# A change to a kernel

A Trainium2 kernel in raw Bass. Each change is traced through the code before it is run; then its result is given, and at the end why.

## The inputs

From the reference program:

~~~python
kernel_name = 'mk_gnn_resnorm_d2_gnn_r8_6d0a05'
~~~

The reference program's inputs, by name, type and shape:

~~~text
x: float32 [50000, 16]
src: int32 [850000]
dst: int32 [850000]
edge_type_6: int32 [850000]
edge_type_8: int32 [850000]
L0_gnn_W: float32 [5, 8, 8]
L0_gnn_Bv: float32 [5, 8]
L1_gnn_W1: float32 [8, 16, 16]
L1_gnn_root1: float32 [16, 16]
L1_gnn_b1: float32 [16]
L1_gnn_W2: float32 [8, 16, 16]
L1_gnn_root2: float32 [16, 16]
L1_gnn_b2: float32 [16]
~~~

## The kernel

This version passes the check below. Parts that the changes do not touch are left out, as marked.

~~~python
import concourse.bass as bass
from concourse import mybir
from contextlib import ExitStack
F32 = mybir.dt.float32
BF16 = mybir.dt.bfloat16
U16 = mybir.dt.uint16
I16 = mybir.dt.int16
I32 = mybir.dt.int32
ALU = mybir.AluOpType
ACT = mybir.ActivationFunctionType
AX = mybir.AxisListType
P = 128
FEAT = 16
NODES1 = 50000
EDGES = 850000
CH = 8
NODES0 = NODES1 // CH
ROW0 = CH * FEAT
TYPES0 = 5
RELS = 8
EPS = 1e-5
TILES = 6656
LISTS = P
PER = TILES // LISTS
COLS = PER * P
LAST_VALID = EDGES - (LISTS - 1) * COLS
FULL_TILES = EDGES // P
WINS = -(-NODES1 // P)
STEPS = 7040
SPAN_BITS = 6
SPAN = 1 << SPAN_BITS
SPANS = STEPS // SPAN
GROUP = 8
GROUPS = STEPS // GROUP
RING = 13
RTILES = RING * SPAN
TURNS = TILES // RTILES
HOLD = -(-(WINS - 1 + SPAN - 1) // SPAN)
ACC_WINS = 400
WINS0 = -(-NODES0 // P)
TAIL0 = NODES0 - (WINS0 - 1) * P
SPAN0 = 32
RING0 = 4
RTILES0 = RING0 * SPAN0
BLOCKS0 = TILES // SPAN0
PER_ROUND = 8
TILE_ROUNDS = BLOCKS0 // PER_ROUND
ROUNDS = -(-(FULL_TILES + WINS0) // (SPAN0 * PER_ROUND))
GATES = 220
PARTS = 4
TPW = 7
SETS = WINS0 // TPW
CHUNK = TPW * CH
assert TILES == TURNS * RTILES and TILES * P >= EDGES and STEPS >= FULL_TILES + WINS
assert STEPS - (WINS - 1) <= TILES and ACC_WINS >= WINS - 1 + GROUP and WINS0 == SETS * TPW
assert ROUNDS * PER_ROUND <= GATES and HOLD + 1 < RING and RING0 >= 3
class Steps:
    def __init__(self, eng, sem, done=0):
        self.eng, self.sem, self.n, self.done = eng, sem, 0, done
    def __call__(self, ins):
        ins.then_inc(self.sem, 1)
        self.n += 1
    def wait(self):
        self.eng.wait_ge(self.sem, self.done + self.n)
class Scope:
    def __init__(self, nc, ctx, prefix):
        self.nc, self.ctx, self.prefix = nc, ctx, prefix
        self.sems = []
        ctx.callback(self.clear)
    def clear(self):
        if self.sems:
            self.nc.clear_and_free_semaphores(self.sems)
            self.nc.all_engine_barrier()
    def sb(self, name, shape, dt=F32):
        return self.ctx.enter_context(self.nc.sbuf_tensor(f"{self.prefix}_{name}", shape, dt))
    def ps(self, name, shape):
        return self.ctx.enter_context(self.nc.psum_tensor(f"{self.prefix}_{name}", shape, F32))
    def sem(self, name):
        self.sems.append(self.nc.alloc_semaphore(name=f"{self.prefix}_{name}"))
        return self.sems[-1]
    def block(self):
        return self.ctx.enter_context(self.nc.Block())
def fetch(pool, out, table, idx, count, landed):
    for j in range(count):
        pool.indirect_dma_start(out=out[:, j, :], out_offset=None, in_=table,
                                in_offset=bass.IndirectOffsetOnAxis(ap=idx[:, j:j + 1], axis=0)).then_inc(landed, 16)
def load_x(eng, env, x_sb, landed):
    eng.dma_start(x_sb[:, 0:WINS0 - 1, :], env.x[0:(WINS0 - 1) * P * CH, :]
                  .rearrange("(t n o) b -> n t (o b)", n=P, o=CH)).then_inc(landed, 16)
    eng.dma_start(x_sb[0:TAIL0, WINS0 - 1, :], env.x[(WINS0 - 1) * P * CH:NODES1, :]
                  .rearrange("(n o) b -> n (o b)", o=CH)).then_inc(landed, 16)
LIST_PARTS = ((0, 112), (112, 127))
def load_list(eng, to, frm, landed):
    for a, z in LIST_PARTS:
        eng.dma_start(to[a:z, :], frm[a * COLS:z * COLS].rearrange("(p c) -> p c", c=COLS)).then_inc(landed, 16)
    eng.dma_start(to[LISTS - 1:LISTS, 0:LAST_VALID],
                  frm[(LISTS - 1) * COLS:EDGES].rearrange("(p c) -> p c", p=1)).then_inc(landed, 16)
def stage_edges(nc, env):
    width = TYPES0 * ROW0
    with ExitStack() as ctx:
        s = Scope(nc, ctx, "ed")
        src = s.sb("src", [P, COLS], I32)
        typ6 = s.sb("typ6", [P, COLS], I32)
        typ8 = s.sb("typ8", [P, COLS], I32)
        flat = s.sb("flat", [P, COLS])
        x_sb = s.sb("x_sb", [P, WINS0, ROW0])
# ... lines 107 to 135 left out
        got = s.sb("got", [P, SPAN // PARTS, P], I32)
        pad = s.sb("pad", [16, (TILES * P - EDGES) // 16], I32)
        turn_ps = [s.ps(f"turn_ps{b}", [P, 512]) for b in range(2)]
        mul_ps = s.ps("mul_ps", [P, 2, 512])
        bend_ps = s.ps("bend_ps", [P, 512])
        wide_ps = [s.ps(f"wide_ps{b}", [P, 4, P]) for b in range(2)]
        small_in, x_in, last_in, src_in, type6_in, type8_in, dst_stored, padded, iotas = map(s.sem, (
            "small_in", "x_in", "last_in", "src_in", "type6_in", "type8_in", "dst_stored", "padded", "iotas"))
        mix_ready, staged, turned, back, multiplied, read_out, step = map(s.sem, (
            "mix_ready", "staged", "turned", "back", "multiplied", "read_out", "step"))
        below_ready, bend_ready, steps_ready, tables_ready, tables_out, tables_back = map(s.sem, (
            "below_ready", "bend_ready", "steps_ready", "tables_ready", "tables_out", "tables_back"))
        got_in, got_ready, got_turned, got_used = [s.sem(f"got_in{b}") for b in range(PARTS)], s.sem("got_ready"), s.sem(
            "got_turned"), s.sem("got_used")
        idx0_ready, idx1_ready, wide_turned, wide_read, idx_out = map(s.sem, (
            "idx0_ready", "idx1_ready", "wide_turned", "wide_read", "idx_out"))
        stored = [s.sem(f"stored{b}") for b in range(2)]
        block = s.block()
        table0 = env.table0.rearrange("(n r) f -> n (r f)", n=NODES0)
        batches = PER // 4
        half, part = SPAN // 2, SPAN // PARTS
        @block.sync
        def _(sp):
            sp.wait_ge(padded, 1)
            strided = env.dst[0:FULL_TILES * P].rearrange("(t q) -> t q", q=P)[:, P - 1:P]
            for a, z in LIST_PARTS:
                sp.dma_start(last_i[a:z, :], strided[a * PER:z * PER, :].rearrange("(p k) q -> p (k q)", k=PER)
                             ).then_inc(last_in, 16)
            left = FULL_TILES - (LISTS - 1) * PER
            sp.dma_start(last_i[LISTS - 1:LISTS, 0:left], strided[(LISTS - 1) * PER:, :].rearrange(
                "(p k) q -> p (k q)", k=left)).then_inc(last_in, 16)
            sp.wait_ge(padded, 2)
            load_x(sp, env, x_sb, x_in)
            sp.dma_start(env.dst_d[0:EDGES].rearrange("(a b) -> a b", a=2000),
                         env.dst.rearrange("(a b) -> a b", a=2000)).then_inc(dst_stored, 16)
            sp.dma_start(env.dst_d[EDGES:].rearrange("(a b) -> a b", a=16), pad[:, :]).then_inc(dst_stored, 16)
            sp.dma_start(env.gate_t[0:1, 0:BLOCKS0], env.dst[0:(BLOCKS0 - 1) * SPAN0 * P + 1]
                         [0::SPAN0 * P].rearrange("(a k) -> a k", a=1)).then_inc(dst_stored, 16)
            sp.wait_ge(padded, 5)
            load_list(sp, src, env.src, src_in)
            load_list(sp, typ6, env.type6, type6_in)
            load_list(sp, typ8, env.type8, type8_in)
            for t in range(WINS0):
                rows = TAIL0 if t == WINS0 - 1 else P
                sp.wait_ge(read_out, t + 1)
                sp.dma_start(table0[t * P:t * P + rows, :], out[0:rows, t % 2, :]).then_inc(stored[t % 2], 16)
            sp.wait_ge(tables_ready, 1)
            for to, frm in ((env.step_d, step_v), (env.step0_d, step_v0)):
                sp.dma_start(to.rearrange("(p j) -> p j", j=SPAN), frm[0:SPANS, :]).then_inc(tables_out, 16)
            for to, frm in ((env.first_d, first_w), (env.first0_d, first_w0)):
                sp.dma_start(to.rearrange("(p j) -> p j", j=SPAN // GROUP), frm[0:SPANS, :]).then_inc(tables_out, 16)
            sp.dma_start(env.gate_d.rearrange("(p j) -> p j", j=2), gate_w[0:SPANS, :]).then_inc(tables_out, 16)
            sp.dma_start(env.need_d.rearrange("(p j) -> p j", j=1), need[0:SPANS, :]).then_inc(tables_out, 16)
            sp.wait_ge(tables_out, 96)
            for to, frm in ((env.steps, env.step_d), (env.steps0, env.step0_d), (env.firsts, env.first_d),
                            (env.firsts0, env.first0_d), (env.gate_w, env.gate_d), (env.needs, env.need_d)):
                sp.dma_start(to[:, :], frm.rearrange("(a k) -> a k", a=1)).then_inc(tables_back, 16)
            sp.wait_ge(wide_read, batches)
            sp.dma_start(env.idx0_d, typ6[:, :]).then_inc(idx_out, 16)
            sp.wait_ge(wide_read, 2 * batches)
            sp.dma_start(env.idx1_d, typ8[:, :]).then_inc(idx_out, 16)
            sp.wait_ge(idx_out, 32)
            sp.wait_ge(tables_back, 96)
            sp.wait_ge(dst_stored, 48)
            for b in range(2):
                sp.wait_ge(stored[b], 16 * ((WINS0 + 1 - b) // 2))
        @block.gpsimd
        def _(pool):
            nc.gpsimd.iota(win_id[:, :], pattern=[[1, WINS]], base=0, channel_multiplier=0,
                           allow_small_or_imprecise_dtypes=True).then_inc(iotas, 1)
            nc.gpsimd.iota(step_id[:, :], pattern=[[1, SPAN]], base=0, channel_multiplier=SPAN,
                           allow_small_or_imprecise_dtypes=True).then_inc(iotas, 1)
            nc.gpsimd.iota(env.lane_id[:, :], pattern=[[1, P]], base=0, channel_multiplier=0,
                           allow_small_or_imprecise_dtypes=True).then_inc(iotas, 1)
            nc.gpsimd.iota(env.rel_id[:, :], pattern=[[1, RELS]], base=0, channel_multiplier=0,
                           allow_small_or_imprecise_dtypes=True).then_inc(iotas, 1)
            pool.wait_ge(steps_ready, 1)
            pool.wait_ge(dst_stored, 48)
            rows = env.dst_d.rearrange("(t q) -> t q", q=P)
            for b in range(PARTS):
                if b:
                    pool.wait_ge(got_turned, b * part // 4)
                fetch(pool, got[0:SPANS], rows, step_i[0:SPANS, b * part:(b + 1) * part], part, got_in[b])
        @block.scalar
        def _(act):
            for i in range(CH):
                act.dma_start(rep[i * FEAT:(i + 1) * FEAT, :],
                              env.w0[i:i + 1, :].to_broadcast([FEAT, TYPES0 * CH])).then_inc(small_in, 16)
            act.dma_start(bias_in[:, :], env.b0.rearrange("(a t) o -> a (t o)", a=1)).then_inc(small_in, 16)
            act.dma_start(env.ident[:, :], env.eye).then_inc(small_in, 16)
            act.wait_ge(x_in, 32)
            def stage(t):
                if t > 1:
                    act.wait_ge(turned, t - 1)
                nc.scalar.copy(xt[:, t % 2, :], x_sb[:, t, :]).then_inc(staged, 1)
            stage(0)
            for t in range(WINS0):
                if t + 1 < WINS0:
                    stage(t + 1)
                act.wait_ge(turned, t + 1)
                if t > 1:
                    act.wait_ge(multiplied, t - 1)
                nc.scalar.copy(x_turned[:, t % 2, :], turn_ps[t % 2][:, 0:P]).then_inc(back, 1)
                act.wait_ge(multiplied, t + 1)
                if t > 1:
                    act.wait_ge(stored[t % 2], 16 * (t // 2))
                nc.scalar.copy(out[:, t % 2, 0:512], mul_ps[:, 0, :])
                nc.scalar.copy(out[:, t % 2, 512:width], mul_ps[:, 1, 0:width - 512]).then_inc(read_out, 1)
            def turned_lists(to, done):
                view = to[:, :].rearrange("q (p k) -> q k p", k=PER)
                for n in range(batches):
                    act.wait_ge(wide_turned, done + n + 1)
                    nc.scalar.copy(view[:, 4 * n:4 * n + 4, :], wide_ps[n % 2][:, :, :]).then_inc(wide_read, 1)
            act.wait_ge(idx0_ready, 1)
            turned_lists(typ6, 0)
            by_step = env.local[:, :].rearrange("e (p j) -> e j p", j=SPAN)
            for n in range(SPAN // 4):
                act.wait_ge(got_turned, n + 1)
                nc.scalar.copy(by_step[:, 4 * n:4 * n + 4, :], turn_ps[n % 2][:, :].rearrange(
                    "e (j p) -> e j p", j=4)[:, :, 0:SPANS]).then_inc(got_used, 1)
            act.wait_ge(idx1_ready, 1)
            turned_lists(typ8, batches)
        @block.tensor
        def _(pe):
            pe.wait_ge(small_in, 16 * (CH + 2))
            pe.wait_ge(below_ready, 1)
            nc.tensor.matmul(bend_ps[:, 0:WINS], ones[:, :], below[:, :], start=True, stop=True
                             ).then_inc(bend_ready, 1)
            pe.wait_ge(mix_ready, 1)
            def turn(t):
                pe.wait_ge(staged, t + 1)
                if t > 1:
                    pe.wait_ge(back, t - 1)
                nc.tensor.transpose(turn_ps[t % 2][:, 0:P], xt[:, t % 2, :], env.ident[:, :]).then_inc(turned, 1)
            turn(0)
            for t in range(WINS0):
                if t + 1 < WINS0:
                    turn(t + 1)
                pe.wait_ge(back, t + 1)
                if t:
                    pe.wait_ge(read_out, t)
                for k, (a, z) in enumerate(((0, 512), (512, width))):
                    nc.tensor.matmul(mul_ps[:, k, 0:z - a], x_turned[:, t % 2, :], mix[:, a:z], start=True, stop=False)
                    last = nc.tensor.matmul(mul_ps[:, k, 0:z - a], one_row[:, :], bias_row[:, a:z],
                                            start=False, stop=True)
                last.then_inc(multiplied, 1)
            def turn_lists(ready, done):
                pe.wait_ge(ready, 1)
                for n in range(batches):
                    if done + n > 1:
                        pe.wait_ge(wide_read, done + n - 1)
                    for j in range(4):
                        k = 4 * n + j
                        last = nc.tensor.transpose(wide_ps[n % 2][:, j, :], flat[:, k * P:(k + 1) * P], env.ident[:, :])
                    last.then_inc(wide_turned, 1)
            turn_lists(idx0_ready, 0)
            pe.wait_ge(back, WINS0)
            for n in range(SPAN // 4):
                if n % (part // 4) == 0:
                    pe.wait_ge(got_ready, n // (part // 4) + 1)
                if n > 1:
                    pe.wait_ge(got_used, n - 1)
                for j in range(4):
                    k = (4 * n + j) % part
                    last = nc.tensor.transpose(turn_ps[n % 2][:, j * P:j * P + SPANS],
                                               got[0:SPANS, k, :].bitcast(F32), env.ident[0:SPANS, 0:SPANS])
                last.then_inc(got_turned, 1)
            turn_lists(idx1_ready, batches)
        @block.vector
        def _(dve):
            st = Steps(dve, step)
            nc.vector.memset(last_i[:, :], NODES1).then_inc(padded, 1)
            nc.vector.memset(x_sb[:, WINS0 - 1, :], 0.0)
            nc.vector.memset(pad[:, :], NODES1)
            nc.vector.memset(env.gate_t[:, :], NODES1).then_inc(padded, 1)
            nc.vector.memset(src[:, LAST_VALID:], 0).then_inc(padded, 1)
            nc.vector.memset(typ6[:, LAST_VALID:], 0).then_inc(padded, 1)
            nc.vector.memset(typ8[:, LAST_VALID:], 0).then_inc(padded, 1)
            nc.vector.memset(one_row[:, :], 1.0)
            st(nc.vector.memset(ones[:, :], 1.0))
# ... lines 316 to 322 left out
            for a, z in ((0, 256), (256, WINS)):
# ... lines 324 to 329 left out
                st.wait()
            dve.sem_inc(below_ready, 1)
            dve.wait_ge(small_in, 16 * (CH + 2))
            st(nc.vector.tensor_reduce(lane[:, :], env.ident[:, :].rearrange("p (o b) -> p b o", b=FEAT),
# ... lines 334 to 340 left out
            st.wait()
            dve.sem_inc(mix_ready, 1)
            dve.wait_ge(bend_ready, 1)
            st(nc.vector.tensor_tensor(bend[:, :], bend_ps[:, 0:WINS], win_id[:, :], ALU.add))
            st.wait()
            lasts = WINS - 1
            for b in range(2):
                view = cmp[:, 0:half * lasts].rearrange("p (j w) -> p j w", w=lasts)
                st(nc.vector.tensor_tensor(view, bend[:, 0:lasts].unsqueeze(1).to_broadcast([P, half, lasts]),
                                           step_id[:, b * half:(b + 1) * half].unsqueeze(2)
                                           .to_broadcast([P, half, lasts]), ALU.is_lt))
                st.wait()
                st(nc.vector.tensor_reduce(step_w[:, b * half:(b + 1) * half], view, AX.X, ALU.add))
                st.wait()
            st(nc.vector.tensor_tensor(step_t[:, :], step_id[:, :], step_w[:, :], ALU.subtract))
            st.wait()
            st(nc.vector.tensor_copy(step_i[:, :], step_t[:, :]))
            st.wait()
            dve.sem_inc(steps_ready, 1)
            grouped = step_w[:, :].rearrange("p (g j) -> p g j", j=GROUP)
            st(nc.vector.tensor_tensor(step_c[:, :].rearrange("p (g j) -> p g j", j=GROUP), grouped,
# ... lines 362 to 409 left out
def stage_sum0(nc, env):
    with ExitStack() as ctx:
        s = Scope(nc, ctx, "s0")
        rows = s.sb("rows", [P, RTILES0, ROW0])
        idx = s.sb("idx", [P, RING0, SPAN0], I32)
# ... lines 415 to 418 left out
        start, free, hot_ready, multiplied, added = map(s.sem, ("start", "free", "hot_ready", "multiplied", "added"))
        idx_in = [s.sem(f"idx_in{b}") for b in range(RING0)]
        landed = [s.sem(f"landed{b}") for b in range(RING0)]
# ... lines 422 to 425 left out
            def load(k):
                return eng.value_load(gate[0:1, bass.ds(k, 1)])
# ... lines 428 to 435 left out
        def _(sp):
            def body(b, turn, k):
                sp.wait_ge(free, k + 1)
                sp.dma_start(idx[:, b, :], env.idx0_d[:, bass.ds(k * SPAN0, SPAN0)]).then_inc(idx_in[b], 16)
            each_block(sp, env.gate_t, NODES0, TILE_ROUNDS, body)
        @block.gpsimd
        def _(pool):
            pool.wait_ge(start, 1)
            def body(b, turn, k):
                pool.wait_ge(idx_in[b], (turn + 1) * 16)
                pool.sem_inc(claimed, 1)
                fetch(pool, rows[:, b * SPAN0:(b + 1) * SPAN0], env.table0, idx[:, b], SPAN0, landed[b])
            each_block(pool, env.gate_t, NODES0, TILE_ROUNDS, body)
        @block.tensor
        def _(pe):
            pe.wait_ge(start, 1)
            pe.sem_inc(free, 2)
            def body(b, turn, k):
                with pe.If(pe.value_load(env.gate_t[0:1, bass.ds(k, 1)]) < NODES0):
                    pe.wait_ge(landed[b], (turn + 1) * (16 * SPAN0))
                for g in range(per):
                    _, where = nc.values_load_multi_w_load_instructions(
                        env.steps0[0:1, bass.ds(k * SPAN0 + g * GROUP, GROUP)], engines=[pe.engine],
                        min_val=0, max_val=RTILES0 * GROUP - 1)
                    pe.wait_ge(hot_ready, k * per + g + 1)
                    pe.wait_ge(added, k * per + g + 1)
                    for c in range(2):
                        nc.tensor.matmul(ps[g % 2][:, c * 512:(c + 1) * 512], zero[:, 0:P], zero[:, :],
                                         start=True, stop=False, skip_group_check=True)
                    for j, v in enumerate(where):
                        last = nc.tensor.matmul(ps[g % 2][:, bass.ds((v % GROUP) * ROW0, ROW0)], hot[:, g % 2, j, :],
                                                rows[:, bass.ds(v // GROUP, 1), :].rearrange("e a f -> e (a f)"),
                                                start=False, stop=True, skip_group_check=True)
                    last.then_inc(multiplied, 1)
                pe.sem_inc(free, 1)
            each_block(pe, env.gate_w, WINS0, ROUNDS, body)
        @block.vector
        def _(dve):
            nc.vector.memset(zero[:, :], 0.0)
            nc.vector.memset(env.acc0[:, :, :], 0.0)
            nc.vector.tensor_copy(iota_ps[:, 0:P], env.lane_id[:, :])
            nc.vector.memset(rows[:, :, :], 0.0).then_inc(start, 1)
            dve.wait_ge(start, 1)
            dve.sem_inc(added, 2)
            def body(b, turn, k):
                def add(g):
                    first = dve.value_load(env.firsts0[0:1, bass.ds(k * per + g, 1)], min_val=0, max_val=WINS0)
                    at = env.acc0[:, bass.ds(first, GROUP), :]
                    dve.wait_ge(multiplied, k * per + g + 1)
                    dve.wait_ge(added, k * per + g + 2)
                    nc.vector.tensor_tensor(at, at, ps[g % 2][:, :].rearrange("n (w f) -> n w f", f=ROW0),
                                            ALU.add).then_inc(added, 1)
                for g in range(per):
                    if g > 1:
                        add(g - 2)
                    local = env.local[:, bass.ds(k * SPAN0 + g * GROUP, GROUP)]
                    nc.vector.tensor_tensor(hot[:, g % 2, :, :], iota_ps[:, 0:P].unsqueeze(1).to_broadcast(
                        [P, GROUP, P]), local.unsqueeze(2).to_broadcast([P, GROUP, P]), ALU.is_equal
                        ).then_inc(hot_ready, 1)
                add(per - 2)
                add(per - 1)
            each_block(dve, env.gate_w, WINS0, ROUNDS, body)
# ... lines 498 to 516 left out
class Table:
    def __init__(self, nc, env, s, values, weights, table, root_d, root_sb, by_window):
        self.nc, self.env, self.values = nc, env, values
        self.root_d, self.root_sb, self.by_window = root_d, root_sb, by_window
# ... lines 521 to 536 left out
    def load_weights(self, eng):
        for i in range(CH):
            eng.dma_start(self.rep[i * FEAT:(i + 1) * FEAT, 0:RELS * FEAT].rearrange("b (r c) -> b r c", c=FEAT),
                          self.w.rearrange("r b c -> b r c")).then_inc(self.weights_in, 16)
            eng.dma_start(self.rep[i * FEAT:(i + 1) * FEAT, RELS * FEAT:], self.root).then_inc(self.weights_in, 16)
    def make_mix(self, dve):
        nc, st = self.nc, Steps(dve, self.mix_step)
# ... lines 544 to 555 left out
    def pe(self, pe):
        nc = self.nc
        pe.wait_ge(self.mix_ready, 1)
        def turn(t):
            pe.wait_ge(self.staged, t + 1)
            if t > 1:
                pe.wait_ge(self.back, t - 1)
            nc.tensor.transpose(self.turn_ps[t % 2][:, 0:P], self.xt[:, t % 2, :],
                                self.env.ident[:, :]).then_inc(self.turned, 1)
# ... lines 565 to 579 left out
        def stage(t):
            if t > 1:
                act.wait_ge(self.turned, t - 1)
            nc.scalar.copy(self.xt[:, t % 2, :], self.values[:, t, :]).then_inc(self.staged, 1)
        def turn_back(t):
            act.wait_ge(self.turned, t + 1)
            if t > 1:
                act.wait_ge(self.multiplied, t - 1)
            nc.scalar.copy(self.x_turned[:, t % 2, :], self.turn_ps[t % 2][:, 0:P]).then_inc(self.back, 1)
# ... lines 589 to 600 left out
    def dve(self, dve):
        nc = self.nc
        for t in range(WINS0):
            dve.wait_ge(self.multiplied, t + 1)
            if t > 1:
                dve.wait_ge(self.stored[t % 2], (t // 2) * self.per_tile())
            nc.vector.tensor_copy(self.out[:, t % 2, 512:1024], self.mul_ps[t % 2][:, 1, :])
            to = self.out[:, t % 2, 1024:] if self.root_d is not None else self.root_sb[:, t, :]
            nc.vector.tensor_copy(to, self.mul_ps[t % 2][:, 2, 0:ROW0]).then_inc(self.read_rest, 1)
    def per_tile(self):
        return 16 if self.root_d is None else 32
    def sp(self, sp):
        for t in range(WINS0):
            rows = TAIL0 if t == WINS0 - 1 and not self.by_window else P
            sp.wait_ge(self.read_out, t + 1)
            sp.wait_ge(self.read_rest, t + 1)
            at = slice(t * P * CH, t * P * CH + rows * CH)
            pattern = "(o n) c -> n o c" if self.by_window else "(n o) c -> n o c"
            sp.dma_start(self.flat[at, :].rearrange(pattern, o=CH), self.out[0:rows, t % 2, 0:self.width]
                         .rearrange("n (o c) -> n o c", o=CH)).then_inc(self.stored[t % 2], 16)
            if self.root_d is not None:
                at = slice(t * P * CH, (t + 1) * P * CH)
                sp.dma_start(self.root_d[at, :].rearrange("(n o) c -> n (o c)", o=CH),
                             self.out[:, t % 2, self.width:]).then_inc(self.stored[t % 2], 16)
        for b in range(2):
            sp.wait_ge(self.stored[b], self.per_tile() * ((WINS0 + 1 - b) // 2))
def stage_x1(nc, env, weights, table):
    slots = WINS0 * CH
    with ExitStack() as ctx:
# ... lines 630 to 638 left out
        def _(sp):
            sp.wait_ge(zeroed, 1)
            load_x(sp, env, x_sb, loaded)
            tb.load_weights(sp)
            sp.wait_ge(x1_ready, 1)
            sp.dma_start(env.x1_d.rearrange("(t n o) b -> n t (o b)", n=P, o=CH), x_sb[:, :, :]).then_inc(x1_stored, 16)
            tb.sp(sp)
            sp.wait_ge(x1_stored, 16)
        @block.scalar
        def _(act):
            act.wait_ge(var_ready, 1)
            nc.scalar.activation(var[:, :], var[:, :], ACT.Sqrt).then_inc(rooted, 1)
            tb.act(act)
        @block.tensor
        def _(pe):
            tb.pe(pe)
        @block.vector
        def _(dve):
            st = Steps(dve, step)
            nc.vector.memset(x_sb[:, WINS0 - 1, :], 0.0).then_inc(zeroed, 1)
            tb.make_mix(dve)
            dve.wait_ge(loaded, 32)
            layer0 = env.acc0[:, 0:WINS0, :]
            st(nc.vector.tensor_tensor(x_sb[:, :, :], x_sb[:, :, :], layer0, ALU.add))
            st.wait()
            def root():
                dve.sem_inc(var_ready, 1)
                dve.wait_ge(rooted, 1)
            layer_norm(nc, st, x_sb[:, :, :].rearrange("p t (o b) -> p (t o) b", b=FEAT),
                       layer0.rearrange("p t (o b) -> p (t o) b", b=FEAT), mean[:, :], var[:, :], slots, root)
            dve.sem_inc(x1_ready, 1)
            dve.sem_inc(tb.values_ready, 1)
            tb.dve(dve)
class Norm:
    def __init__(self, nc, env, s, ps):
        self.nc, self.env = nc, env
# ... lines 675 to 683 left out
        small = ps[:, 3584:4096]
        self.ends_ps = small[0:RELS, 0:2 * P].rearrange("r (j p) -> r j p", j=2)
        self.start_ps = small[:, 2 * P:2 * P + 2 * RELS].rearrange("p (j r) -> p j r", j=2)
        self.wide_ps = small[:, 0:2 * P].rearrange("p (j q) -> p j q", j=2)
        self.turn_ps = [ps[:, b * 512:(b + 1) * 512].rearrange("q (k p) -> q k p", k=4) for b in (5, 6)]
        self.before = s.sb("before", [P, 1], I32)
        self.after = s.sb("after", [P, 1], I32)
# ... lines 691 to 694 left out
        self.back_row = s.sb("back_row", [P, P])
        self.ends = s.sb("ends", [P, 2, RELS])
        self.carry_in = s.sb("carry_in", [RELS, 2, P])
        self.carry_row = s.sb("carry_row", [RELS, 2, P])
        self.start_row = s.sb("start_row", [RELS, 2, P])
        self.start = s.sb("start", [P, 2, RELS])
        (self.padded, self.type_in, self.dst_in, self.summed, self.wide_ready, self.wide_turned, self.turned,
         self.rows_ready, self.returned, self.step, self.norm_ready, self.list_turned, self.list_read) = map(s.sem, (
             "padded", "type_in", "dst_in", "summed", "wide_ready", "wide_turned", "turned", "rows_ready", "returned",
             "nstep", "norm_ready", "list_turned", "list_read"))
        self.batches = PER // 4
    def sp(self, sp):
        env = self.env
        sp.wait_ge(self.padded, 1)
        sp.dma_start(self.count[:, :].bitcast(I32), env.dst_d.rearrange("(p c) -> p c", c=COLS)
                     ).then_inc(self.dst_in, 16)
        sp.dma_start(self.before[1:P, :], env.dst_d[0:(P - 1) * COLS].rearrange("(p c) -> p c", c=COLS)
                     [:, COLS - 1:COLS]).then_inc(self.dst_in, 16)
        sp.dma_start(self.after[0:P - 1, :], env.dst_d[COLS:P * COLS].rearrange("(p c) -> p c", c=COLS)
                     [:, 0:1]).then_inc(self.dst_in, 16)
        load_list(sp, self.norm[:, :].bitcast(I32), env.type8, self.type_in)
    def pe(self, pe):
# ... lines 717 to 724 left out
        for j in range(2):
            nc.tensor.transpose(self.start_ps[:, j, :], self.start_row[:, j, :],
                                ident[0:RELS, 0:RELS]).then_inc(self.returned, 1)
        pe.wait_ge(self.norm_ready, 1)
        for n in range(self.batches):
# ... lines 730 to 735 left out
    def act(self, act):
        view = self.env.big0[:, :].rearrange("q (p k) -> q k p", k=PER)
        for n in range(self.batches):
            act.wait_ge(self.list_turned, n + 1)
            self.nc.scalar.copy(view[:, 4 * n:4 * n + 4, :], self.turn_ps[n % 2]).then_inc(self.list_read, 1)
    def dve(self, dve):
        nc, env = self.nc, self.env
        st = Steps(dve, self.step)
        nc.vector.memset(self.before[:, :], -1)
        nc.vector.memset(self.after[:, :], NODES1 + 1)
        nc.vector.memset(self.norm[:, :].bitcast(I32)[:, LAST_VALID:], 0).then_inc(self.padded, 1)
        dst = self.count[:, :].bitcast(I32)
# ... lines 748 to 763 left out
        for seg, col in ((self.in_first, first), (self.in_last, last)):
            st(nc.vector.tensor_scalar(seg, dst, col, -float(2 * RELS), ALU.is_equal, ALU.mult))
        st.wait()
        dve.sem_inc(self.wide_ready, 1)
        dve.wait_ge(self.type_in, 48)
        st(nc.vector.tensor_copy(self.rel, typ))
# ... lines 770 to 772 left out
        st.wait()
        for r in range(RELS):
            for j, seg in enumerate((self.in_first, self.in_last)):
                st(nc.vector.tensor_scalar(self.junk, seg, float(r - 2 * RELS), 0.0, ALU.is_equal, ALU.add,
                                           accum_out=self.ends[:, j, r:r + 1]))
                st.wait()
# ... lines 779 to 784 left out
        st.wait()
        dve.sem_inc(self.summed, 1)
        dve.wait_ge(self.turned, 2)
        cont = self.cont_row[0:RELS, 1:P]
        st(nc.vector.tensor_tensor(self.carry_in[:, 0, 1:P], cont, self.ends_ps[:, 1, 0:P - 1], ALU.mult))
        st(nc.vector.tensor_tensor(self.carry_in[:, 1, 0:P - 1], cont, self.ends_ps[:, 0, 1:P], ALU.mult))
        st.wait()
        st(nc.vector.tensor_tensor_scan(self.carry_row[:, 0, :], self.pass_row[0:RELS, :], self.carry_in[:, 0, :], 0.0,
                                        ALU.mult, ALU.add))
        st(nc.vector.tensor_tensor_scan(self.carry_row[:, 1, ::-1], self.back_row[0:RELS, ::-1],
                                        self.carry_in[:, 1, ::-1], 0.0, ALU.mult, ALU.add))
        st.wait()
        st(nc.vector.tensor_copy(self.start_row[:, 0, :], self.carry_row[:, 0, :]))
        st(nc.vector.tensor_tensor(self.start_row[:, 1, 0:P - 1], self.carry_row[:, 0, 1:P],
                                   self.carry_row[:, 1, 0:P - 1], ALU.add))
        st.wait()
        dve.sem_inc(self.rows_ready, 1)
        dve.wait_ge(self.returned, 2)
        st(nc.vector.tensor_copy(self.start[:, :, :], self.start_ps[:, :, :]))
        st.wait()
        count = self.count
        for r in range(RELS):
            st(nc.vector.tensor_scalar(self.mine, self.rel, float(r), None, ALU.is_equal))
            st.wait()
            st(nc.vector.tensor_tensor_scan(count[:, :], self.keep[:, 0:COLS], self.mine, self.start[:, 0, r:r + 1],
                                            ALU.mult, ALU.add))
            st.wait()
            st(nc.vector.tensor_tensor_scan(count[:, ::-1], self.keep[:, COLS:0:-1], count[:, ::-1],
                                            self.start[:, 1, r:r + 1], ALU.mult, ALU.max))
            st.wait()
            st(nc.vector.copy_predicated(self.norm[:, :], self.mine.bitcast(U16), count[:, :]))
            st.wait()
        st(nc.vector.tensor_scalar_max(self.norm[:, :], self.norm[:, :], 1.0))
        st.wait()
        st(nc.vector.reciprocal(self.norm[:, :], self.norm[:, :]))
        st.wait()
        dve.sem_inc(self.norm_ready, 1)
    def carry_col(self, st, dst, j):
        col = self.start[:, j, 0:1]
        at = 0 if j == 0 else COLS - 1
        st(self.nc.vector.tensor_copy(col, dst[:, at:at + 1]))
        return col
def stage_layer(nc, env, name, table, bias, first_layer):
    with ExitStack() as ctx:
        s = Scope(nc, ctx, name)
        rows = s.sb("rows", [P, RTILES, FEAT])
        idx = s.sb("idx", [P, RING, SPAN], I32)
        hot = s.sb("hot", [P, 2, GROUP, P])
        zero = s.sb("zero", [1, P])
        bias_in = s.sb("bias_in", [P, FEAT])
        ps = s.ps("ps", [P, 8 * 512])
        free, claimed, started, hot_ready, multiplied, added, scaled, root_in, other_in, bias_added = map(
            s.sem, ("free", "claimed", "started", "hot_ready", "multiplied", "added", "scaled",
                    "root_in", "other_in", "bias_added"))
        idx_in = [s.sem(f"idx_in{b}") for b in range(RING)]
        landed = [s.sem(f"landed{b}") for b in range(RING)]
        norm = Norm(nc, env, s, ps) if first_layer else None
        sums = [ps[:, b * 512:b * 512 + GROUP * FEAT] for b in range(2)]
        lane_ps = ps[:, 2 * 512:2 * 512 + P]
        acc, root = env.acc, env.root
        per = SPAN // GROUP
        by_node = lambda d: d.rearrange("(w n) f -> n w f", n=P)
        block = s.block()
        @block.sync
        def _(sp):
            for b in range(RING):
                sp.dma_start(idx[:, b, :], env.idx1_d[:, b * SPAN:(b + 1) * SPAN]).then_inc(idx_in[b], 16)
            if norm:
                norm.sp(sp)
            sp.dma_start(bias_in[:, :], bias.rearrange("(a c) -> a c", a=1).to_broadcast([P, FEAT])
                         ).then_inc(root_in, 16)
            sp.wait_ge(started, 1)
            if first_layer:
                sp.dma_start(root, by_node(env.root1_d)).then_inc(root_in, 16)
            else:
                sp.dma_start(env.x1, by_node(env.x1_d)).then_inc(other_in, 16)
            with sp.Fori(0, TURNS - 1) as i:
                for b in range(RING):
                    sp.wait_ge(landed[b], (i + 1) * (16 * SPAN))
                    sp.dma_start(idx[:, b, :], env.idx1_d[:, bass.ds((i + 1) * RTILES + b * SPAN, SPAN)]
                                 ).then_inc(idx_in[b], 16)
            if not first_layer:
                sp.wait_ge(other_in, 16)
        @block.gpsimd
        def _(pool):
            pool.sem_inc(free, RING)
            with pool.Fori(0, TURNS) as i:
                for b in range(RING):
                    pool.wait_ge(idx_in[b], (i + 1) * 16)
                    pool.wait_ge(free, i * RING + b + 1)
                    pool.sem_inc(claimed, 1)
                    fetch(pool, rows[:, b * SPAN:(b + 1) * SPAN], table, idx[:, b], SPAN, landed[b])
        @block.scalar
        def _(act):
            if norm:
                norm.act(act)
                act.wait_ge(norm.list_read, norm.batches)
            with act.Fori(0, TURNS) as i:
                for b in range(RING):
                    act.wait_ge(landed[b], (i + 1) * (16 * SPAN))
                    for j in range(SPAN):
                        at = rows[:, b * SPAN + j, :]
                        last = nc.scalar.activation(at, at, ACT.Copy,
                                                    scale=env.big0[:, bass.ds((i * RING + b) * SPAN + j, 1)])
                    last.then_inc(scaled, 1)
        @block.tensor
        def _(pe):
            if norm:
                norm.pe(pe)
            pe.wait_ge(started, 1)
            def span(m):
                for g in range(per):
                    _, where = nc.values_load_multi_w_load_instructions(
                        env.steps[0:1, bass.ds(m * SPAN + g * GROUP, GROUP)], engines=[pe.engine],
                        min_val=0, max_val=RTILES * GROUP - 1)
                    pe.wait_ge(hot_ready, m * per + g + 1)
                    pe.wait_ge(added, m * per + g + 1)
                    nc.tensor.matmul(sums[g % 2], zero[:, :], zero[:, :], start=True, stop=False,
                                     skip_group_check=True)
                    for j, v in enumerate(where):
                        last = nc.tensor.matmul(sums[g % 2][:, bass.ds((v % GROUP) * FEAT, FEAT)], hot[:, g % 2, j, :],
                                                rows[:, bass.ds(v // GROUP, 1), :].rearrange("e a f -> e (a f)"),
                                                start=False, stop=True, skip_group_check=True)
                    last.then_inc(multiplied, 1)
            def wait_tiles(m):
                need = pe.value_load(env.needs[0:1, bass.ds(m, 1)], min_val=1, max_val=TURNS * RING)
                pe.wait_ge(scaled, need)
            with pe.Fori(0, HOLD) as m:
                wait_tiles(m)
                span(m)
            with pe.Fori(HOLD, SPANS) as m:
                wait_tiles(m)
                span(m)
                pe.sem_inc(free, 1)
        @block.vector
        def _(dve):
            if norm:
                norm.dve(dve)
                dve.wait_ge(norm.list_read, norm.batches)
            nc.vector.memset(zero[:, :], 0.0)
            nc.vector.memset(acc[:, :, :], 0.0)
            nc.vector.tensor_copy(lane_ps, env.lane_id[:, :]).then_inc(started, 1)
            dve.wait_ge(started, 1)
            dve.sem_inc(added, 2)
            def span(m):
                def add(g):
                    first = dve.value_load(env.firsts[0:1, bass.ds(m * per + g, 1)], min_val=0, max_val=WINS - 1)
                    at = acc[:, bass.ds(first, GROUP), :]
                    dve.wait_ge(multiplied, m * per + g + 1)
                    dve.wait_ge(added, m * per + g + 2)
                    nc.vector.tensor_tensor(at, at, sums[g % 2].rearrange("n (w f) -> n w f", f=FEAT), ALU.add
                                            ).then_inc(added, 1)
                for g in range(per):
                    if g > 1:
                        add(g - 2)
                    local = env.local[:, bass.ds(m * SPAN + g * GROUP, GROUP)]
                    nc.vector.tensor_tensor(hot[:, g % 2, :, :], lane_ps.unsqueeze(1).to_broadcast([P, GROUP, P]),
                                            local.unsqueeze(2).to_broadcast([P, GROUP, P]), ALU.is_equal
                                            ).then_inc(hot_ready, 1)
                add(per - 2)
                add(per - 1)
            with dve.Fori(0, SPANS) as m:
                span(m)
            dve.wait_ge(root_in, 32 if first_layer else 16)
            nc.vector.tensor_tensor(root, root, bias_in[:, :].unsqueeze(1).to_broadcast([P, CH * WINS0, FEAT]),
                                    ALU.add).then_inc(bias_added, 1)
            dve.wait_ge(bias_added, 1)
            dve.wait_ge(added, GROUPS + 2)
            nodes = acc[:, 0:CH * WINS0, :]
            nc.vector.tensor_tensor(nodes, nodes, root, ALU.add).then_inc(bias_added, 1)
            dve.wait_ge(bias_added, 2)
            if first_layer:
                nc.vector.tensor_scalar(nodes, nodes, 0.0, None, ALU.max).then_inc(bias_added, 1)
                dve.wait_ge(bias_added, 3)
def stage_middle(nc, env, weights, table):
    with ExitStack() as ctx:
        s = Scope(nc, ctx, "mid")
        values = env.acc[:, 0:CH * WINS0, :].rearrange("n (t o) f -> n t (o f)", o=CH)
        root = env.root.rearrange("n (t o) f -> n t (o f)", o=CH)
        tb = Table(nc, env, s, values, weights, table, None, root, True)
        block = s.block()
        @block.sync
        def _(sp):
            tb.load_weights(sp)
            tb.sp(sp)
        @block.scalar
        def _(act):
            tb.act(act)
        @block.tensor
        def _(pe):
            tb.pe(pe)
        @block.vector
        def _(dve):
            tb.make_mix(dve)
            dve.sem_inc(tb.values_ready, 1)
            tb.dve(dve)
def stage_output(nc, env):
    with ExitStack() as ctx:
        s = Scope(nc, ctx, "end")
        big = s.sb("big", [P, CHUNK, FEAT])
        stat1 = s.sb("stat1", [P, CHUNK])
        stat2 = s.sb("stat2", [P, CHUNK])
        step, asked, answered, finished, stored = map(s.sem, ("step", "asked", "answered", "finished", "stored"))
        block = s.block()
        @block.sync
        def _(sp):
            for c in range(TPW):
                sp.wait_ge(finished, c + 1)
                a, z = c * CHUNK, min((c + 1) * CHUNK, WINS - 1)
                sp.dma_start(env.out[a * P:z * P, :].rearrange("(w n) f -> n w f", n=P), env.acc[:, a:z, :]
                             ).then_inc(stored, 16)
            rest = NODES1 - (WINS - 1) * P
            sp.dma_start(env.out[(WINS - 1) * P:NODES1, :], env.acc[0:rest, WINS - 1, :]).then_inc(stored, 16)
            sp.wait_ge(stored, 16 * (TPW + 1))
        @block.scalar
        def _(act):
            for c in range(TPW):
                here = env.acc[:, c * CHUNK:(c + 1) * CHUNK, :]
                act.wait_ge(asked, c * 3 + 1)
                nc.scalar.activation(big[:, :, :], here, ACT.Exp).then_inc(answered, 1)
                act.wait_ge(asked, c * 3 + 2)
                nc.scalar.activation(stat1[:, :], stat1[:, :], ACT.Ln).then_inc(answered, 1)
                act.wait_ge(asked, c * 3 + 3)
                nc.scalar.activation(stat2[:, :], stat2[:, :], ACT.Sqrt).then_inc(answered, 1)
        @block.vector
        def _(dve):
            st = Steps(dve, step)
            stat = lambda v: v.unsqueeze(2).to_broadcast([P, CHUNK, FEAT])
            for c in range(TPW):
                here = env.acc[:, c * CHUNK:(c + 1) * CHUNK, :]
                x1 = env.x1[:, c * CHUNK:(c + 1) * CHUNK, :]
                def ask(n):
                    dve.sem_inc(asked, 1)
                    dve.wait_ge(answered, c * 3 + n)
                st(nc.vector.tensor_reduce(stat1[:, :], here, AX.X, ALU.max))
                st.wait()
                st(nc.vector.tensor_tensor(here, here, stat(stat1[:, :]), ALU.subtract))
                st.wait()
                ask(1)
                st(nc.vector.tensor_reduce(stat1[:, :], big[:, :, :], AX.X, ALU.add))
                st.wait()
                ask(2)
                st(nc.vector.tensor_tensor(here, here, stat(stat1[:, :]), ALU.subtract))
                st.wait()
                st(nc.vector.tensor_tensor(here, here, x1, ALU.add))
                st.wait()
                layer_norm(nc, st, here, big[:, :, :], stat1[:, :], stat2[:, :], CHUNK, lambda: ask(3))
                dve.sem_inc(finished, 1)
class Env:
    pass
def gnn_layers(nc, x, src, dst, type6, type8, w0, b0, w1, root1, bias1, w2, root2, bias2, eye, out):
    env = Env()
    env.x, env.src, env.dst, env.type6, env.type8, env.eye, env.out = x, src, dst, type6, type8, eye, out
    env.w0, env.b0 = w0, b0
    dram = lambda name, shape, dt=F32: nc.dram_tensor(name, shape, dt, kind="Internal").ap()
    env.dst_d = dram("dst_d", (TILES * P,), I32)
    env.idx0_d = dram("idx0_d", (P, TILES), I32)
    env.idx1_d = dram("idx1_d", (P, TILES), I32)
    env.step_d = dram("step_d", (STEPS,), I16)
    env.step0_d = dram("step0_d", (STEPS,), I16)
    env.first_d = dram("first_d", (GROUPS,), I32)
    env.first0_d = dram("first0_d", (GROUPS,), I32)
    env.gate_d = dram("gate_d", (GATES,), I32)
    env.need_d = dram("need_d", (SPANS,), I32)
    env.table0 = dram("table0", (NODES0 * TYPES0, ROW0))
    nodes = WINS0 * CH * P
    table1 = dram("table1", (NODES1 * RELS, FEAT))
    table2 = dram("table2", (nodes * RELS, FEAT))
    env.root1_d = dram("root1_d", (nodes, FEAT))
    env.x1_d = dram("x1_d", (nodes, FEAT))
    with ExitStack() as ctx:
        ctx.enter_context(nc.allow_non_contiguous_dma(reason="single columns of the edge list; nodes by window"))
        s = Scope(nc, ctx, "all")
        env.ident = s.sb("ident", [P, P])
        env.lane_id = s.sb("lane_id", [P, P])
        env.rel_id = s.sb("rel_id", [P, RELS])
        env.local = s.sb("local", [P, STEPS], BF16)
        env.steps = s.sb("steps", [1, STEPS], I16)
        env.firsts = s.sb("firsts", [1, GROUPS], I32)
        env.needs = s.sb("needs", [1, SPANS], I32)
        with ExitStack() as early:
            e = Scope(nc, early, "early")
            env.steps0 = e.sb("steps0", [1, STEPS], I16)
            env.firsts0 = e.sb("firsts0", [1, GROUPS], I32)
            env.gate_w = e.sb("gate_w", [1, GATES], I32)
            env.gate_t = e.sb("gate_t", [1, GATES], I32)
            stage_edges(nc, env)
            env.acc0 = e.sb("acc0", [P, WINS0 + GROUP, ROW0])
            stage_sum0(nc, env)
            stage_x1(nc, env, (w1, root1), table1)
        env.big0 = s.sb("big0", [P, COLS])
        env.big1 = s.sb("big1", [P, COLS])
        env.big2 = s.sb("big2", [P, COLS])
        env.big3 = s.sb("big3", [P, COLS + 8])
        env.acc = env.big1[:, 0:ACC_WINS * FEAT].rearrange("n (w f) -> n w f", f=FEAT)
        env.root = env.big2[:, 0:CH * WINS0 * FEAT].rearrange("n (w f) -> n w f", f=FEAT)
        env.x1 = env.big3[:, 0:CH * WINS0 * FEAT].rearrange("n (w f) -> n w f", f=FEAT)
# ... lines 1082 to 1085 left out
def kernel(**inputs):
    import numpy as _np
    import concourse.bacc as _bacc
    from concourse import mybir as _mybir
    from concourse.bass_utils import run_bass_kernel_spmd as _run
    nc = _bacc.Bacc("TRN2", target_bir_lowering=False, num_devices=1)
    names = ["x", "src", "dst", "edge_type_6", "edge_type_8", "L0_gnn_W", "L0_gnn_Bv", "L1_gnn_W1",
             "L1_gnn_root1", "L1_gnn_b1", "L1_gnn_W2", "L1_gnn_root2", "L1_gnn_b2", "eye"]
    arrays, args = {}, []
    for name in names:
        a = _np.eye(P, dtype=_np.float32) if name == "eye" else _np.asarray(inputs[name])
        if name == "L0_gnn_W":
            a = a.transpose(2, 0, 1).reshape(CH, TYPES0 * CH)
        a = _np.ascontiguousarray(a)
        arrays[f"in_{name}_dram"] = a
        args.append(nc.dram_tensor(f"in_{name}_dram", a.shape, _mybir.dt.from_np(a.dtype), kind="ExternalInput").ap())
    args.append(nc.dram_tensor("out_0_dram", (NODES1, FEAT), _mybir.dt.float32, kind="ExternalOutput").ap())
# ... lines 1103 to 1106 left out
~~~

## The check

Each version is built for the chip and then run in the instruction-level simulator with its race detector on. The run must end, and the outputs must be finite and agree with the reference within bounds. A version can fail by a data race, a semaphore race, a deadlock, NaN or inf, wrong values, a read of memory that it has not written, or a refusal by the build. The simulator fills memory that was never written with NaN and refuses most reads of bytes that still belong to an earlier tile. The race detector takes semaphore waits and drains, with what follows from them, as order. Queue order serves between TensorE's matmuls and transposes, except in the row-tile case below; on another engine it does not order a compute instruction's write after an earlier compute instruction's read, whatever the distance. It also counts as data races, when nothing orders them, two engines on one PSUM bank and 32-partition quadrant, reads included; two matmuls from different row tiles of one tiling mode into one bank and quadrant; and two Pool instructions in which different Q7 cores both read or both write the same 16 partitions, the cores being counted from each operand's start partition. A wait on an engine's compute instruction covers its earlier compute instructions. Most reads of SBUF or PSUM bytes last written under another tensor's name are refused, padding included.

## Change 1, to the kernel above

~~~diff
--- before.py
+++ after.py
@@ -33,6 +33,8 @@
 GROUP = 8
 GROUPS = STEPS // GROUP
 RING = 13
+BY_SP = 1
+BY_POOL = SPAN - BY_SP
 RTILES = RING * SPAN
 TURNS = TILES // RTILES
 HOLD = -(-(WINS - 1 + SPAN - 1) // SPAN)
@@ -193,8 +195,9 @@
             sp.wait_ge(wide_read, batches)
             sp.dma_start(env.idx0_d, typ6[:, :]).then_inc(idx_out, 16)
             sp.wait_ge(wide_read, 2 * batches)
-            sp.dma_start(env.idx1_d, typ8[:, :]).then_inc(idx_out, 16)
-            sp.wait_ge(idx_out, 32)
+            sp.dma_start(env.idx1_d[:, TILES:], typ8[:, 0:RTILES]).then_inc(idx_out, 16)
+            sp.dma_start(env.idx1_d[:, 0:TILES], typ8[:, :]).then_inc(idx_out, 16)
+            sp.wait_ge(idx_out, 48)
             sp.wait_ge(tables_back, 96)
             sp.wait_ge(dst_stored, 48)
             for b in range(2):
@@ -830,6 +833,7 @@
         rows = s.sb("rows", [P, RTILES, FEAT])
         idx = s.sb("idx", [P, RING, SPAN], I32)
         hot = s.sb("hot", [P, 2, GROUP, P])
+        row_idx = s.sb("row_idx", [1, 2, P], I32)
         zero = s.sb("zero", [1, P])
         bias_in = s.sb("bias_in", [P, FEAT])
         ps = s.ps("ps", [P, 8 * 512])
@@ -838,31 +842,64 @@
                     "root_in", "other_in", "bias_added"))
         idx_in = [s.sem(f"idx_in{b}") for b in range(RING)]
         landed = [s.sem(f"landed{b}") for b in range(RING)]
+        rows_in = [s.sem(f"rows_in{b}") for b in range(RING)]
+        row_idx_in, rows_claimed = s.sem("row_idx_in"), s.sem("rows_claimed")
         norm = Norm(nc, env, s, ps) if first_layer else None
         sums = [ps[:, b * 512:b * 512 + GROUP * FEAT] for b in range(2)]
         lane_ps = ps[:, 2 * 512:2 * 512 + P]
         acc, root = env.acc, env.root
         per = SPAN // GROUP
+        table_rows = NODES1 * RELS
         by_node = lambda d: d.rearrange("(w n) f -> n w f", n=P)
         block = s.block()
         @block.sync
         def _(sp):
-            for b in range(RING):
-                sp.dma_start(idx[:, b, :], env.idx1_d[:, b * SPAN:(b + 1) * SPAN]).then_inc(idx_in[b], 16)
+            def load_idx(n, b):
+                at = bass.ds(n * SPAN, SPAN) if not isinstance(n, int) else slice(n * SPAN, (n + 1) * SPAN)
+                sp.dma_start(idx[:, b, :], env.idx1_d[:, at]).then_inc(idx_in[b], 16)
+            def load_row_idx(n, half):
+                at = bass.ds(n * SPAN + BY_POOL, 1) if not isinstance(n, int) else slice(
+                    n * SPAN + BY_POOL, (n + 1) * SPAN)
+                sp.dma_start(row_idx[:, half, :], env.idx1_d[:, at].rearrange("q a -> a q")).then_inc(row_idx_in, 16)
+            def turn(i):
+                for b in range(RING):
+                    n = i * RING + b
+                    half = n % 2 if isinstance(i, int) else bass.ds(n % 2, 1)
+                    sp.wait_ge(row_idx_in, 16 * (n + 1))
+                    load_row_idx(n + 1, (n + 1) % 2 if isinstance(i, int) else bass.ds((n + 1) % 2, 1))
+                    sp.wait_ge(free, n + 1)
+                    sp.sem_inc(rows_claimed, 1)
+                    for c in range(P // 4):
+                        _, where = nc.values_load_multi_w_load_instructions(
+                            row_idx[0:1, half, 4 * c:4 * c + 4], engines=[sp.engine],
+                            min_val=0, max_val=table_rows - 1)
+                        for j, v in enumerate(where):
+                            q = 4 * c + j
+                            sp.dma_start(rows[q:q + 1, b * SPAN + BY_POOL, :], table[bass.ds(v, 1), :]
+                                         ).then_inc(rows_in[b], 16)
+                    if isinstance(i, int) and n == 0:
+                        continue
+                    sp.wait_ge(landed[b - 1], (16 * BY_POOL) * ((i + 1) if b else i))
+                    load_idx(n + RING - 1, (b - 1) % RING)
+            for b in range(RING - 1):
+                load_idx(b, b)
+            load_row_idx(0, 0)
             if norm:
                 norm.sp(sp)
             sp.dma_start(bias_in[:, :], bias.rearrange("(a c) -> a c", a=1).to_broadcast([P, FEAT])
                          ).then_inc(root_in, 16)
+            load_idx(RING - 1, RING - 1)
+            turn(0)
             sp.wait_ge(started, 1)
             if first_layer:
                 sp.dma_start(root, by_node(env.root1_d)).then_inc(root_in, 16)
             else:
                 sp.dma_start(env.x1, by_node(env.x1_d)).then_inc(other_in, 16)
-            with sp.Fori(0, TURNS - 1) as i:
-                for b in range(RING):
-                    sp.wait_ge(landed[b], (i + 1) * (16 * SPAN))
-                    sp.dma_start(idx[:, b, :], env.idx1_d[:, bass.ds((i + 1) * RTILES + b * SPAN, SPAN)]
-                                 ).then_inc(idx_in[b], 16)
+            with sp.Fori(1, TURNS) as i:
+                turn(i)
+            for b in range(RING):
+                sp.wait_ge(idx_in[b], 16 * (TURNS + 1))
+            sp.wait_ge(row_idx_in, 16 * (TURNS * RING + 1))
             if not first_layer:
                 sp.wait_ge(other_in, 16)
         @block.gpsimd
@@ -873,7 +910,7 @@
                     pool.wait_ge(idx_in[b], (i + 1) * 16)
                     pool.wait_ge(free, i * RING + b + 1)
                     pool.sem_inc(claimed, 1)
-                    fetch(pool, rows[:, b * SPAN:(b + 1) * SPAN], table, idx[:, b], SPAN, landed[b])
+                    fetch(pool, rows[:, b * SPAN:(b + 1) * SPAN], table, idx[:, b], BY_POOL, landed[b])
         @block.scalar
         def _(act):
             if norm:
@@ -881,7 +918,8 @@
                 act.wait_ge(norm.list_read, norm.batches)
             with act.Fori(0, TURNS) as i:
                 for b in range(RING):
-                    act.wait_ge(landed[b], (i + 1) * (16 * SPAN))
+                    act.wait_ge(landed[b], (i + 1) * (16 * BY_POOL))
+                    act.wait_ge(rows_in[b], (i + 1) * (16 * BY_SP * P))
                     for j in range(SPAN):
                         at = rows[:, b * SPAN + j, :]
                         last = nc.scalar.activation(at, at, ACT.Copy,
@@ -1039,7 +1077,7 @@
     dram = lambda name, shape, dt=F32: nc.dram_tensor(name, shape, dt, kind="Internal").ap()
     env.dst_d = dram("dst_d", (TILES * P,), I32)
     env.idx0_d = dram("idx0_d", (P, TILES), I32)
-    env.idx1_d = dram("idx1_d", (P, TILES), I32)
+    env.idx1_d = dram("idx1_d", (P, TILES + RTILES), I32)
     env.step_d = dram("step_d", (STEPS,), I16)
     env.step0_d = dram("step0_d", (STEPS,), I16)
     env.first_d = dram("first_d", (GROUPS,), I32)
~~~

### Trace

1. The diff, in order.
 - Constants: BY_SP = 1, BY_POOL = 63.
 - stage_edges, SP: the `idx1_d` store becomes two, to columns 6656.. (832 of them, from `typ8[:, 0:RTILES]`) and to 0..6655; the `idx_out` wait goes from 32 to 48.
 - stage_layer: new SBUF `row_idx` [1, 2, 128] I32; new semaphores `rows_in[13]`, `row_idx_in`, `rows_claimed`.
 - stage_layer, SP: new `load_idx`, `load_row_idx`, `turn`; `turn(0)` is run before `started`, turns 1..7 in a Fori; closing waits on every `idx_in[b]` and on `row_idx_in`.
 - Pool fetches 63 tiles per block instead of 64.
 - ScalarE waits `landed[b]` in steps of 1008 and `rows_in[b]` in steps of 2048.
 - `idx1_d` grows to [128, 7488].

2. Constants: RTILES = 13 * 64 = 832, TURNS = 6656 / 832 = 8, blocks n = 0..103.

3. The `idx1_d` stores. `typ8` is [P, 6656], so `typ8[:, 0:832]` is in bounds. The destinations are disjoint, 6656..7487 and 0..6655. Both are issued after `sp.wait_ge(wide_read, 2 * batches)`, so the ScalarE writes are done. `idx_out` gets 16 from idx0 and 32 from these, 48 in all, as waited. The tail is therefore written before later stages read it.

4. Is any read of `idx1_d` beyond 7488? The last `load_idx(n + RING - 1, ...)` has n = 103, block 115, columns 7360..7423. The last `load_row_idx(104)` reads column 104 * 64 + 63 = 6719. Both are inside and both written.

5. Block-index slots. Pool at turn i, slot b waits `idx_in[b]` >= 16(i+1). SP loads blocks 0..11, then 12, before `turn(0)`. In turn 0 at b = 1 it waits `landed[0]` >= 1008 and does `load_idx(13, 0)`; at b = 12, n = 12, it waits `landed[11]` and does `load_idx(24, 11)`. In turn 1 at b = 0, n = 13, it waits `landed[12]` >= 1008 * 1 and does `load_idx(25, 12)`. Each overwrite follows all 63 gathers that read the old indices. A middle trip, i = 4, b = 5, n = 57: waits `landed[4]` >= 5040, loads block 69 = 5 * 13 + 4, slot 4. Correct.

6. Does the early phase stall? `turn(0)` needs `free` >= 13 at most, and Pool starts with `pool.sem_inc(free, RING)`. It needs `landed[0..11]`, which Pool reaches from the 13 initial loads. Neither needs `started`. For the first layer, `norm.sp` waits only on `padded`, set by VectorE at once. Then SP waits `started`, which depends on Norm's DMAs, already issued. No cycle. In turn 1 SP waits `free` >= 14, given by PE after HOLD + 1 spans; HOLD = ceil((390+63)/64) = 8. Those spans need the scaled tiles of early blocks, whose row gathers were issued in turn 0. That progresses.

7. Row gathers. Each block issues 32 * 4 = 128 DMAs of one row, each adding 16 to `rows_in[b]`: 2048 per turn, and ScalarE waits `(i + 1) * (16 * BY_SP * P)` = 2048(i+1). Agreement; the final value is 16384. Partition q takes index `row_idx[..., q]`, which comes from idx1_d[q, n*64+63], the same value Pool used for that tile. The bound `table_rows - 1` = 399999 suits node * 8 + type. PE's reads of the old rows precede `free`, which SP waits for before these DMAs; the ScalarE scaling is before PE's `scaled` wait.

8. `row_idx` halves. Block n's indices are waited by `row_idx_in` >= 16(n+1), with only one load outstanding, so the count is exact. The load for n+1 overwrites the half that SP's register loads read in block n-1. Does anything order that? No semaphore between them covers it: `row_idx_in` for n was issued before those loads. The register loads belong to the sequencer that later issues the DMA, and the gathers just issued use their values. The Trainium skill does not say how a detector treats a sequencer load followed by its own DMA. This remains a possible race, not a certain one.

9. Operands with a dynamic half. In the Fori, `row_idx[:, half, :]` with a `bass.ds` of length 1 keeps that dimension: [1, 1, 128] against [1, 128] from DRAM, 128 elements each; the value loads get [1, 1, 4]. Whether the builder demands equal rank is not shown by the printed lines. A small risk of refusal.

10. Space. `row_idx` adds 1 KiB per partition. In bytes the printed buffers are: big0..3 106528, rows 53248, local and steps 28160, hot 8192, firsts, needs and idx 7288, ident, lane_id and rel_id 1056, `zero`, `bias_in`, `row_idx` 1600; about 206072, plus about 3.7 KiB of printed Norm buffers, against about 208 KiB. Some Norm lines are left out, so the total cannot be formed.

11. The closing waits. `for b in range(RING): sp.wait_ge(idx_in[b], 16 * (TURNS + 1))` asks 144 of each slot, that is, nine loads. Slots 0..11: one initial load plus one at b = slot + 1 in each of 8 turns, nine, 144. Slot 12: the initial `load_idx(RING - 1, RING - 1)`, plus the load at b = 0. At turn 0 that one is skipped by `if isinstance(i, int) and n == 0: continue`. So it occurs for i = 1..7 only: seven. Total eight, 128.

12. Cross-check by blocks: the loads cover 0..115, which is 116 blocks, while 13 * 9 = 117. The missing one is block 116 = 8 * 13 + 12, slot 12. Nobody else increments `idx_in[12]`. Does Pool's own use suffer? It asks at most 16 * 8 = 128, so the work completes, and then SP stands at `idx_in[12]` >= 144 for ever. The block never ends, in the first use of stage_layer.

13. The remaining wait, `row_idx_in` >= 16 * 105 = 1680: one initial and 104 loads, 105, met.

14. Weighing: the unmet wait on `idx_in[12]` is certain on every schedule. Ahead of it in time stand only the possible race on the `row_idx` half and a possible rank refusal, neither established. The forecast is that SP hangs at the end of the first layer's sum, at 128 against 144.

Verdict before the run: it deadlocks (chance of passing: 4 in 100).

### Result

The version deadlocked.

~~~text
DeadlockException: Deadlock detected!
simulate(): machine quiescent with 5 timeline(s) still parked — deadlock:
  The program has branches, so an instruction said to be still to come may never run.
  Core 0: SP is stuck at I-58342 (EventSemaphore): l1_idx_in12 (Sem122) is 128 and must be >= 144. Everything found on this core that adds to it has run; SP I-33850 (DMACopy, kernel.py:859) is the last in program order.
  Core 0: PL is stuck at I-71009 (EventSemaphore, just before kernel.py:74): barrier_Pool_Activation_PE_DVE_SP_gather (Sem96) is 3 and must be >= 4. SP I-71006 (Drain) would add 1, but comes 2 instructions after I-58342, where SP is stuck; 32 more instructions would add to it.
  Core 0: PE is stuck at I-71003 (EventSemaphore): barrier_Pool_Activation_PE_DVE_SP_release (Sem97) is 0 and must be >= 1. PL I-71010 (EventSemaphore, just before kernel.py:74) would add 4, but comes 1 instruction after I-71009, where PL is stuck; 8 more instructions would add to it.
  Core 0: ACT is stuck at I-71001 (EventSemaphore): barrier_Pool_Activation_PE_DVE_SP_release (Sem97) is 0 and must be >= 1. PL I-71010 (EventSemaphore, just before kernel.py:74) would add 4, but comes 1 instruction after I-71009, where PL is stuck; 8 more instructions would add to it.
  Core 0: DVE is stuck at I-71005 (EventSemaphore, just after kernel.py:995): barrier_Pool_Activation_PE_DVE_SP_release (Sem97) is 0 and must be >= 1. PL I-71010 (EventSemaphore, just before kernel.py:74) would add 4, but comes 1 instruction after I-71009, where PL is stuck; 8 more instructions would add to it.
~~~

## Trying a fix

Steps 11 and 12 found it. SP is parked at the closing wait: `l1_idx_in12` stands at 128, from eight loads, against 144. The other four engines wait at the block's end barrier for SP. The repair asks slot 12 for `16 * TURNS`, the other slots for 144.

~~~diff
--- before.py
+++ after.py
@@ -899,5 +899,5 @@
                 turn(i)
             for b in range(RING):
-                sp.wait_ge(idx_in[b], 16 * (TURNS + 1))
+                sp.wait_ge(idx_in[b], 16 * (TURNS + 1 if b < RING - 1 else TURNS))
             sp.wait_ge(row_idx_in, 16 * (TURNS * RING + 1))
             if not first_layer:
~~~

Each closing wait now equals what its slot receives: 144 for slots 0 to 11, 128 for slot 12, so every index load is still covered and SP reaches the barrier. No buffer, DMA or increment is added. The second use of `stage_layer` has the same counts. What remains is a fault hidden so far, such as a wrong value, which the deadlock report does not exclude. Chance of passing: 85 in 100.

The patched version passed the check.

The run confirms the new count: 128 for slot 12 and 144 for the others let SP finish both uses of `stage_layer`, though the patched version was not run on a chip. The patch cures the fault, adds no order and gives up nothing of the change. Loading block 116, columns 7424 to 7487, after the last `landed[12]` would also meet the old wait, with a load that nothing uses.

## Why change 1 failed

A wait, closing or not, may ask no more than what the increments that can run without it supply. Before the change SP had no closing wait on `idx_in`; each slot got 8 loads, and Pool's waits asked for exactly those. A chip would be harmed too: the Trainium skill's page "Debugging Trainium Hangs" lists unsatisfiable semaphore waits as a cause of hangs, and no other line adds to that slot.

The trace in hindsight. The forecast was right: step 11 decided it by counting loads per slot, and step 12 confirmed it by blocks. Step 8 left open the reuse of a `row_idx` half, and step 9 the rank of the dynamic slice. The failing version was built and ran, which closes step 9 and the space question of step 10. The patched version keeps the lines of step 8 and passes, so the check accepts that reuse; whether a chip orders SP's register loads before the later DMA into that half is not shown by these runs.

To carry over. When a ring's refill is shifted by one slot and its first trip is skipped, count the increments of each slot separately, above all those of the slot whose refill is skipped, before trusting one closing wait value for all slots.
